# First full version of the DLRM tower: hand-synchronised five-engine pipeline with split-precision pairwise interaction, look-ahead gathers and an interleaved three-layer MLP

A Trainium2 kernel in raw Bass, reviewed for correctness before it was run.

## The reference

~~~python
import numpy as np
import jax
import jax.numpy as jnp
def _softmax(x, axis=-1):
    return jax.nn.softmax(x, axis=axis)
def _gelu(x):
    return jax.nn.gelu(x, approximate=True)
def _silu(x):
    return jax.nn.silu(x)
def _sigmoid(x):
    return jax.nn.sigmoid(x)
def _layernorm(x, axis=-1, eps=1e-05):
    m = jnp.mean(x, axis=axis, keepdims=True)
    v = jnp.var(x, axis=axis, keepdims=True)
    return (x - m) / jnp.sqrt(v + eps)
def _scatter_add(tgt, idx, src, axis=0):
    return tgt.at[idx].add(src)
def _segment_sum(src, seg, n):
    return jax.ops.segment_sum(src, seg, n)
kernel_name = 'mk_dlrm_tower_d1_rec_r8_17b2c2'
def setup_inputs(seed: int=0):
    np.random.seed(seed)
    _w = jnp.asarray
    def _rec_inputs():
        import jax
        import jax.numpy as jnp
        _tk = jax.random.key(seed)
        dense_ctx = jax.random.normal(jax.random.fold_in(_tk, 190), (2048, 16), jnp.float32)
        ids = jnp.stack([jax.random.randint(jax.random.fold_in(_tk, 200 + f), (2048,), 0, v, jnp.int32) for f, v in enumerate([1000, 125000, 12500, 1250, 12500, 125000, 1000, 12500, 125000, 1000, 1000, 1250, 12500, 12500, 1250, 1000, 1250, 12500, 1250, 12500, 1000, 1000, 1000, 12500, 1250, 1250, 1250, 1000, 1250, 1000, 1000, 1000])], axis=1)
        tbl_0 = 0.05 * jax.random.normal(jax.random.fold_in(_tk, 500 + 0), (1000, 64), jnp.float32)
        tbl_1 = 0.05 * jax.random.normal(jax.random.fold_in(_tk, 500 + 1), (125000, 64), jnp.float32)
        tbl_2 = 0.05 * jax.random.normal(jax.random.fold_in(_tk, 500 + 2), (12500, 64), jnp.float32)
        tbl_3 = 0.05 * jax.random.normal(jax.random.fold_in(_tk, 500 + 3), (1250, 64), jnp.float32)
        tbl_4 = 0.05 * jax.random.normal(jax.random.fold_in(_tk, 500 + 4), (12500, 64), jnp.float32)
        tbl_5 = 0.05 * jax.random.normal(jax.random.fold_in(_tk, 500 + 5), (125000, 64), jnp.float32)
        tbl_6 = 0.05 * jax.random.normal(jax.random.fold_in(_tk, 500 + 6), (1000, 64), jnp.float32)
        tbl_7 = 0.05 * jax.random.normal(jax.random.fold_in(_tk, 500 + 7), (12500, 64), jnp.float32)
        tbl_8 = 0.05 * jax.random.normal(jax.random.fold_in(_tk, 500 + 8), (125000, 64), jnp.float32)
        tbl_9 = 0.05 * jax.random.normal(jax.random.fold_in(_tk, 500 + 9), (1000, 64), jnp.float32)
        tbl_10 = 0.05 * jax.random.normal(jax.random.fold_in(_tk, 500 + 10), (1000, 64), jnp.float32)
        tbl_11 = 0.05 * jax.random.normal(jax.random.fold_in(_tk, 500 + 11), (1250, 64), jnp.float32)
        tbl_12 = 0.05 * jax.random.normal(jax.random.fold_in(_tk, 500 + 12), (12500, 64), jnp.float32)
        tbl_13 = 0.05 * jax.random.normal(jax.random.fold_in(_tk, 500 + 13), (12500, 64), jnp.float32)
        tbl_14 = 0.05 * jax.random.normal(jax.random.fold_in(_tk, 500 + 14), (1250, 64), jnp.float32)
        tbl_15 = 0.05 * jax.random.normal(jax.random.fold_in(_tk, 500 + 15), (1000, 64), jnp.float32)
        tbl_16 = 0.05 * jax.random.normal(jax.random.fold_in(_tk, 500 + 16), (1250, 64), jnp.float32)
        tbl_17 = 0.05 * jax.random.normal(jax.random.fold_in(_tk, 500 + 17), (12500, 64), jnp.float32)
        tbl_18 = 0.05 * jax.random.normal(jax.random.fold_in(_tk, 500 + 18), (1250, 64), jnp.float32)
        tbl_19 = 0.05 * jax.random.normal(jax.random.fold_in(_tk, 500 + 19), (12500, 64), jnp.float32)
        tbl_20 = 0.05 * jax.random.normal(jax.random.fold_in(_tk, 500 + 20), (1000, 64), jnp.float32)
        tbl_21 = 0.05 * jax.random.normal(jax.random.fold_in(_tk, 500 + 21), (1000, 64), jnp.float32)
        tbl_22 = 0.05 * jax.random.normal(jax.random.fold_in(_tk, 500 + 22), (1000, 64), jnp.float32)
        tbl_23 = 0.05 * jax.random.normal(jax.random.fold_in(_tk, 500 + 23), (12500, 64), jnp.float32)
        tbl_24 = 0.05 * jax.random.normal(jax.random.fold_in(_tk, 500 + 24), (1250, 64), jnp.float32)
        tbl_25 = 0.05 * jax.random.normal(jax.random.fold_in(_tk, 500 + 25), (1250, 64), jnp.float32)
        tbl_26 = 0.05 * jax.random.normal(jax.random.fold_in(_tk, 500 + 26), (1250, 64), jnp.float32)
        tbl_27 = 0.05 * jax.random.normal(jax.random.fold_in(_tk, 500 + 27), (1000, 64), jnp.float32)
        tbl_28 = 0.05 * jax.random.normal(jax.random.fold_in(_tk, 500 + 28), (1250, 64), jnp.float32)
        tbl_29 = 0.05 * jax.random.normal(jax.random.fold_in(_tk, 500 + 29), (1000, 64), jnp.float32)
        tbl_30 = 0.05 * jax.random.normal(jax.random.fold_in(_tk, 500 + 30), (1000, 64), jnp.float32)
        tbl_31 = 0.05 * jax.random.normal(jax.random.fold_in(_tk, 500 + 31), (1000, 64), jnp.float32)
        _rk = jax.random.fold_in(_tk, 7)
        W_top1 = 0.0441942 * jax.random.normal(jax.random.fold_in(_tk, 801), (512, 512), jnp.float32)
        W_top2 = 0.0441942 * jax.random.normal(jax.random.fold_in(_tk, 802), (512, 256), jnp.float32)
        W_top3 = 0.0625 * jax.random.normal(jax.random.fold_in(_tk, 803), (256, 1), jnp.float32)
        b_top1 = jnp.zeros((512,), jnp.float32)
        b_top2 = jnp.zeros((256,), jnp.float32)
        return (dense_ctx, ids, tbl_0, tbl_1, tbl_2, tbl_3, tbl_4, tbl_5, tbl_6, tbl_7, tbl_8, tbl_9, tbl_10, tbl_11, tbl_12, tbl_13, tbl_14, tbl_15, tbl_16, tbl_17, tbl_18, tbl_19, tbl_20, tbl_21, tbl_22, tbl_23, tbl_24, tbl_25, tbl_26, tbl_27, tbl_28, tbl_29, tbl_30, tbl_31, W_top1, b_top1, W_top2, b_top2, W_top3)
    dense_ctx, ids, tbl_0, tbl_1, tbl_2, tbl_3, tbl_4, tbl_5, tbl_6, tbl_7, tbl_8, tbl_9, tbl_10, tbl_11, tbl_12, tbl_13, tbl_14, tbl_15, tbl_16, tbl_17, tbl_18, tbl_19, tbl_20, tbl_21, tbl_22, tbl_23, tbl_24, tbl_25, tbl_26, tbl_27, tbl_28, tbl_29, tbl_30, tbl_31, W_top1, b_top1, W_top2, b_top2, W_top3 = _rec_inputs()
    def _L0_rec_setup():
        import jax, jax.numpy as jnp
        import numpy as np
        B = 256
        NUM_FIELDS = 32
        EMBED = 64
        P = NUM_FIELDS * (NUM_FIELDS - 1) // 2
        _ROW, _COL = np.triu_indices(NUM_FIELDS, k=1)
        ROW_IDX = jnp.asarray(_ROW, dtype=jnp.int32)
        COL_IDX = jnp.asarray(_COL, dtype=jnp.int32)
        key = jax.random.key(seed)
        k1, k2 = jax.random.split(key)
        emb_inputs = jax.random.normal(k1, (B, NUM_FIELDS, EMBED), dtype=jnp.float32)
        fan_in = P * EMBED
        fan_out = EMBED
        std = float(np.sqrt(2.0 / (fan_in + fan_out)))
        kernel = jax.random.normal(k2, (EMBED, P, EMBED), dtype=jnp.float32) * std
        return {'emb_inputs': emb_inputs, 'kernel': kernel}
    _L0_rec_all = _L0_rec_setup()
    _L0_rec_in = {k: v for k, v in _L0_rec_all.items() if k in ('kernel',)}
    del _L0_rec_all
    return {'dense_ctx': dense_ctx, 'ids': ids, 'tbl_0': tbl_0, 'tbl_1': tbl_1, 'tbl_2': tbl_2, 'tbl_3': tbl_3, 'tbl_4': tbl_4, 'tbl_5': tbl_5, 'tbl_6': tbl_6, 'tbl_7': tbl_7, 'tbl_8': tbl_8, 'tbl_9': tbl_9, 'tbl_10': tbl_10, 'tbl_11': tbl_11, 'tbl_12': tbl_12, 'tbl_13': tbl_13, 'tbl_14': tbl_14, 'tbl_15': tbl_15, 'tbl_16': tbl_16, 'tbl_17': tbl_17, 'tbl_18': tbl_18, 'tbl_19': tbl_19, 'tbl_20': tbl_20, 'tbl_21': tbl_21, 'tbl_22': tbl_22, 'tbl_23': tbl_23, 'tbl_24': tbl_24, 'tbl_25': tbl_25, 'tbl_26': tbl_26, 'tbl_27': tbl_27, 'tbl_28': tbl_28, 'tbl_29': tbl_29, 'tbl_30': tbl_30, 'tbl_31': tbl_31, 'W_top1': W_top1, 'b_top1': b_top1, 'W_top2': W_top2, 'b_top2': b_top2, 'W_top3': W_top3, 'L0_rec_kernel': _L0_rec_in['kernel']}
def reference(dense_ctx, ids, tbl_0, tbl_1, tbl_2, tbl_3, tbl_4, tbl_5, tbl_6, tbl_7, tbl_8, tbl_9, tbl_10, tbl_11, tbl_12, tbl_13, tbl_14, tbl_15, tbl_16, tbl_17, tbl_18, tbl_19, tbl_20, tbl_21, tbl_22, tbl_23, tbl_24, tbl_25, tbl_26, tbl_27, tbl_28, tbl_29, tbl_30, tbl_31, W_top1, b_top1, W_top2, b_top2, W_top3, L0_rec_kernel):
    import jax
    import jax.numpy as jnp
    def _L0_rec_ref(emb_inputs, kernel):
        import jax, jax.numpy as jnp
        import numpy as np
        B = 256
        NUM_FIELDS = 32
        EMBED = 64
        P = NUM_FIELDS * (NUM_FIELDS - 1) // 2
        _ROW, _COL = np.triu_indices(NUM_FIELDS, k=1)
        ROW_IDX = jnp.asarray(_ROW, dtype=jnp.int32)
        COL_IDX = jnp.asarray(_COL, dtype=jnp.int32)
        p = emb_inputs[:, ROW_IDX]
        q = emb_inputs[:, COL_IDX]
        return jnp.einsum('bne,hne,bnh->bn', p, kernel, q)
    e = jnp.stack([tbl_0[ids[:, 0]], tbl_1[ids[:, 1]], tbl_2[ids[:, 2]], tbl_3[ids[:, 3]], tbl_4[ids[:, 4]], tbl_5[ids[:, 5]], tbl_6[ids[:, 6]], tbl_7[ids[:, 7]], tbl_8[ids[:, 8]], tbl_9[ids[:, 9]], tbl_10[ids[:, 10]], tbl_11[ids[:, 11]], tbl_12[ids[:, 12]], tbl_13[ids[:, 13]], tbl_14[ids[:, 14]], tbl_15[ids[:, 15]], tbl_16[ids[:, 16]], tbl_17[ids[:, 17]], tbl_18[ids[:, 18]], tbl_19[ids[:, 19]], tbl_20[ids[:, 20]], tbl_21[ids[:, 21]], tbl_22[ids[:, 22]], tbl_23[ids[:, 23]], tbl_24[ids[:, 24]], tbl_25[ids[:, 25]], tbl_26[ids[:, 26]], tbl_27[ids[:, 27]], tbl_28[ids[:, 28]], tbl_29[ids[:, 29]], tbl_30[ids[:, 30]], tbl_31[ids[:, 31]]], axis=1)
    z = _L0_rec_ref(e, L0_rec_kernel)
    z = z.reshape(z.shape[0], -1)
    h = jnp.concatenate([z, dense_ctx], axis=1)
    h = jnp.maximum(h @ W_top1 + b_top1, 0.0)
    h = jnp.maximum(h @ W_top2 + b_top2, 0.0)
    y = h @ W_top3
    return y
_drawn_inputs = setup_inputs
def setup_inputs(seed=0):
    import zlib
    import numpy as np
    out = dict(_drawn_inputs(seed))
    spreads = {'b_top1': (0.0, 0.1), 'b_top2': (0.0, 0.1)}
    factors = {'tbl_0': 8.0,
     'tbl_1': 8.0,
     'tbl_2': 8.0,
     'tbl_3': 8.0,
     'tbl_4': 8.0,
     'tbl_5': 8.0,
     'tbl_6': 8.0,
     'tbl_7': 8.0,
     'tbl_8': 8.0,
     'tbl_9': 8.0,
     'tbl_10': 8.0,
     'tbl_11': 8.0,
     'tbl_12': 8.0,
     'tbl_13': 8.0,
     'tbl_14': 8.0,
     'tbl_15': 8.0,
     'tbl_16': 8.0,
     'tbl_17': 8.0,
     'tbl_18': 8.0,
     'tbl_19': 8.0,
     'tbl_20': 8.0,
     'tbl_21': 8.0,
     'tbl_22': 8.0,
     'tbl_23': 8.0,
     'tbl_24': 8.0,
     'tbl_25': 8.0,
     'tbl_26': 8.0,
     'tbl_27': 8.0,
     'tbl_28': 8.0,
     'tbl_29': 8.0,
     'tbl_30': 8.0,
     'tbl_31': 8.0,
     'L0_rec_kernel': 8.0}
    for name, (base, spread) in spreads.items():
        noise = np.random.default_rng([zlib.crc32(name.encode()), seed]).standard_normal(out[name].shape)
        drawn = base * np.exp(spread * noise) if base else spread * noise
        out[name] = jnp.asarray(drawn.astype(out[name].dtype))
    for name, factor in factors.items():
        out[name] = (out[name] * factor).astype(out[name].dtype)
    return out
~~~

## The kernel

A first version; none has passed the check yet.

The kernel gathers 32 embedding rows per sample, forms the 496 bilinear pair interactions and runs the top MLP, 128 samples per tile and two tiles per loop body. Embeddings and the interaction kernel are each split into a float32r high part and a remainder. These are stacked on the two partition halves, so two float32r matmuls (`eA` and the half-swapped `eB`) recover nearly full fp32 products. Gathers, index loads, casts and transposes for the next tile run during the current tile, and the MLP of earlier tiles is threaded between interaction slots. All ordering is by explicit semaphores, with the first and last bodies peeled around a `Fori` loop.

~~~python
from contextlib import ExitStack
import concourse.bass as bass
from concourse import mybir
ALU = mybir.AluOpType
ACT = mybir.ActivationFunctionType
AX_X = mybir.AxisListType.X
F32 = mybir.dt.float32
F32R = mybir.dt.float32r
I32 = mybir.dt.int32
U32 = mybir.dt.uint32
P = 128
BANK = 512
QF = 4
SLOT = 16
PRING = 4
ACT_PAIRS = 6
def first_pair(i, fields):
    return i * (fields - 1) - i * (i - 1) // 2
def plan(fields):
    pairs = fields * (fields - 1) // 2
    half = SLOT // 2
    sizes = [SLOT] * (pairs // SLOT - 1) + [half, half]
    assert sum(sizes) == pairs and len(sizes) % PRING == 0
    slots, n = [], 0
    for size in sizes:
        segs, m = [], n
        while m < n + size:
            i = max(r for r in range(fields - 1) if first_pair(r, fields) <= m)
            w = min(first_pair(i + 1, fields), n + size) - m
            segs.append((i, i + 1 + m - first_pair(i, fields), m, w))
            m += w
        slots.append((n, size, segs))
        n += size
    return slots
def dlrm_tower(nc, dense, ids, tables, W1, b1, W2, b2, W3, KT, out):
    B, DC = dense.shape
    NF = len(tables)
    D = tables[0].shape[1]
    H1, H2 = W2.shape
    TILES = B // P
    BODIES = TILES // 2
    NP = NF * (NF - 1) // 2
    QUADS = NF // QF
    KC = W1.shape[0] // P
    M1, M2 = H1 // P, H2 // P
    PB = 2 * P
    HB = BANK // D
    SLOTS = plan(NF)
    NS = len(SLOTS)
    assert NP + DC == KC * P and M1 == KC and D == P // 2 and TILES % 2 == 0
    first_use = [min(s for s, (_, _, g) in enumerate(SLOTS) if any(x[0] // QF == q for x in g)) for q in range(QUADS)]
    last_use = [max(s for s, (_, _, g) in enumerate(SLOTS) if any(x[0] // QF == q for x in g)) for q in range(QUADS)]
    ERING = 4
    TR_AT = {1: (0, 2), 3: (0, 3), 8: (0, 4), 14: (0, 5), 20: (0, 6), 24: (0, 7), 27: (1, 0), 30: (1, 1)}
    CAST_AT = {4: (0, 4), 10: (0, 5), 16: (0, 6), 20: (0, 7), 23: (1, 0), 26: (1, 1), 29: (1, 2), 31: (1, 3)}
    for s, (ahead, q) in TR_AT.items():
        before = q + QUADS * ahead - ERING
        assert before < 0 or s >= last_use[before]
        assert s < first_use[q] + NS * ahead
    Z_AT = 4
    L1_AT = {8 + n: (n // 2, n % 2) for n in range(2 * M1)}
    L2_AT = {18 + n: (n // 2, n % 2) for n in range(2 * M2)}
    L3_AT = 25
    EVAC_AT = {6: 0, 13: 1, 17: 2, 23: 3, 27: 4}
    BATCHES = 6
    ctx = ExitStack()
    with ctx:
        def sb(name, shape, dt):
            return ctx.enter_context(nc.sbuf_tensor(name, shape, dt))
        def sem(name):
            return ctx.enter_context(nc.semaphore(name))
        kst = sb("kst", [P, NP * D], F32R)
        E = sb("E", [P, 2, NF, D], F32)
        nat = sb("nat", [P, 2, QF, 2, D], F32R)
        eA = sb("eA", [P, ERING, QF, P], F32R)
        eB = sb("eB", [P, ERING, QF, P], F32R)
        prod = sb("prod", [P, PRING, SLOT * D], F32)
        z = sb("z", [P, 2, KC * P], F32)
        acts = sb("acts", [P, (KC + M1 + M2) * PB], F32)
        zT = acts[:, 0:KC * PB].rearrange("p (k b) -> p k b", k=KC)
        h1T = acts[:, KC * PB:(KC + M1) * PB].rearrange("p (k b) -> p k b", k=M1)
        h2T = acts[:, (KC + M1) * PB:].rearrange("p (k b) -> p k b", k=M2)
        raw = acts[0:D, 0:2 * SLOT * D].rearrange("p (r c) -> p r c", r=2)
        w1 = sb("w1", [P, KC, H1], F32)
        w2 = sb("w2", [P, M1, H2], F32)
        w3 = sb("w3", [P, M2], F32)
        b1c = sb("b1c", [P, M1], F32)
        b2c = sb("b2c", [P, M2], F32)
        ident = sb("ident", [P, P], F32)
        identr = sb("identr", [P, P], F32R)
        idx = sb("idx", [P, 2, NF], I32)
        y = sb("y", [1, PB], F32)
        T = ctx.enter_context(nc.psum_tensor("T", [P, 2, SLOT * D], F32))
        psE = ctx.enter_context(nc.psum_tensor("psE", [P, BANK], F32))
        psM = ctx.enter_context(nc.psum_tensor("psM", [P, 2, BANK], F32))
        idx_in = [sem(f"idx_in{u}") for u in range(2)]
        gathered = [[sem(f"gathered{u}_{q}") for q in range(QUADS)] for u in range(2)]
        dense_in = [sem(f"dense_in{u}") for u in range(2)]
        weights_in = sem("weights_in")
        k_in = [sem(f"k_in{r}") for r in range(2)]
        kh_done = sem("kh_done")
        k_done = sem("k_done")
        ident_0 = sem("ident_0")
        ident_1 = sem("ident_1")
        identr_done = sem("identr_done")
        cast_done = sem("cast_done")
        low_done = sem("low_done")
        e_transposed = sem("e_transposed")
        a_done = sem("a_done")
        b_done = [sem(f"b_done{r}") for r in range(ERING)]
        t_ready = sem("t_ready")
        mult_done = sem("mult_done")
        dve_reduced = sem("dve_reduced")
        act_reduced = sem("act_reduced")
        mlp_pe = sem("mlp_pe")
        mlp_act = sem("mlp_act")
        y_out = sem("y_out")
        def share(size):
            return size - ACT_PAIRS * size // SLOT
        def bodies(eng, body):
            body(0, True, False)
            with eng.Fori(1, BODIES - 1) as b:
                body(b, False, False)
            body(BODIES - 1, False, True)
        def ordinal(b, batch):
            return (b - 1) * BATCHES + 1 + batch
        def z_read(b, u):
            return ordinal(b, 5) + 1 if u == 0 else ordinal(b + 1, 0) + 1
        block = ctx.enter_context(nc.Block())
        @block.sync
        def _(sp):
            def load_k(c):
                n, size, _ = SLOTS[c]
                if c >= 2:
                    sp.wait_ge(k_done, c - 1)
                sp.dma_start(raw[:, c % 2, 0:size * D], KT[:, n * D:(n + size) * D]).then_inc(k_in[c % 2], 16)
            def load_idx(t, u):
                sp.dma_start(idx[:, u, :], ids[bass.ts(t, P), :]).then_inc(idx_in[u], 16)
            def load_dense(t, u):
                sp.dma_start(z[:, u, NP:NP + DC], dense[bass.ts(t, P), :]).then_inc(dense_in[u], 16)
            def swap_halves(Q, r):
                sp.wait_ge(a_done, Q + 1)
                sp.dma_start(eB[0:D, r].bitcast(F32), eA[D:P, r].bitcast(F32)).then_inc(b_done[r], 16)
                sp.dma_start(eB[D:P, r].bitcast(F32), eA[0:D, r].bitcast(F32)).then_inc(b_done[r], 16)
            def store_y(b):
                sp.wait_ge(mlp_act, ordinal(b, 4) + 1)
                sp.dma_start(out[:, bass.ts(b - 1, PB)], y[:, :]).then_inc(y_out, 16)
            load_idx(0, 0)
            load_k(0)
            load_k(1)
            load_idx(1, 1)
            load_dense(0, 0)
            load_dense(1, 1)
            swap_halves(0, 0)
            swap_halves(1, 1)
            def body(b, first, last):
                for u in range(2):
                    t = 2 * b + u
                    for s in range(NS):
                        if first and u == 0 and s + 2 < NS:
                            load_k(s + 2)
                            if s == 2:
                                sp.dma_start(w1[:, :, :], W1.rearrange("(k p) m -> p k m", p=P)).then_inc(weights_in, 16)
                                sp.dma_start(w2[:, :, :], W2.rearrange("(k p) m -> p k m", p=P)).then_inc(weights_in, 16)
                                sp.dma_start(w3[:, :], W3).then_inc(weights_in, 16)
                                sp.dma_start(b1c[:, :], b1).then_inc(weights_in, 16)
                                sp.dma_start(b2c[:, :], b2).then_inc(weights_in, 16)
                        if s == 10 and not (first and u == 0) and not (last and u == 1):
                            sp.wait_ge(mlp_pe, z_read(b - 1 + u, 1 - u))
                            load_dense(t + 1, 1 - u)
                            sp.wait_ge(mult_done, NS * (t - 1) + 2)
                            load_idx(t + 1, 1 - u)
                        if s in TR_AT:
                            ahead, q = TR_AT[s]
                            if not (last and u == 1 and ahead):
                                swap_halves(QUADS * (t + ahead) + q, q % ERING)
                        if u == 0 and s == 29 and not first:
                            store_y(b)
            bodies(sp, body)
            store_y(BODIES)
            sp.wait_ge(y_out, 16 * BODIES)
        @block.gpsimd
        def _(pool):
            def gather(b, u, q):
                for f in range(QF * q, QF * q + QF):
                    nc.gpsimd.indirect_dma_start(
                        out=E[:, u, f, :], out_offset=None, in_=tables[f],
                        in_offset=bass.IndirectOffsetOnAxis(ap=idx[:, u, f:f + 1].bitcast(U32), axis=0),
                    ).then_inc(gathered[u][q], 16)
            def low(Q, u, q):
                pool.wait_ge(cast_done, Q + 1)
                nc.gpsimd.tensor_tensor(nat[:, q % 2, :, 1, :], E[:, u, QF * q:QF * q + QF, :],
                                        nat[:, q % 2, :, 0, :].bitcast(F32), ALU.subtract).then_inc(low_done, 1)
            nc.gpsimd.memset(ident[:, :], 0.0).then_inc(ident_0, 1)
            pool.wait_ge(idx_in[0], 16)
            gather(0, 0, 0)
            pool.wait_ge(ident_0, 1)
            nc.gpsimd.affine_select(out=ident[:, :], in_=ident[:, :], compare_op=ALU.not_equal, fill=1.0,
                                    base=0, pattern=[[-1, P]], channel_multiplier=1).then_inc(ident_1, 1)
            gather(0, 0, 1)
            low(0, 0, 0)
            for q in range(2, QUADS):
                gather(0, 0, q)
                if q == 2:
                    low(1, 0, 1)
            def body(b, first, last):
                for u in range(2):
                    t = 2 * b + u
                    more = not (last and u == 1)
                    def ahead(q):
                        if more:
                            gather(b, 1 - u, q)
                    low(QUADS * t + 2, u, 2)
                    low(QUADS * t + 3, u, 3)
                    if more:
                        pool.wait_ge(idx_in[1 - u], 16 * (b + 1 + u))
                        if not (first and u == 0):
                            pool.wait_ge(mult_done, NS * t)
                    for q in range(4, QUADS):
                        ahead(2 * (q - 4))
                        ahead(2 * (q - 4) + 1)
                        low(QUADS * t + q, u, q)
                    if more:
                        low(QUADS * (t + 1), 1 - u, 0)
                        low(QUADS * (t + 1) + 1, 1 - u, 1)
            bodies(pool, body)
        @block.scalar
        def _(act):
            def cast_k(c):
                n, size, _ = SLOTS[c]
                act.wait_ge(k_in[c % 2], 16 * (c // 2 + 1))
                nc.scalar.activation(kst[0:D, n * D:(n + size) * D], raw[:, c % 2, 0:size * D],
                                     ACT.Copy).then_inc(kh_done, 1)
            def cast(Q, b, u, q, start=False):
                act.wait_ge(gathered[u][q], 16 * QF * (b + 1))
                if not start:
                    act.wait_ge(e_transposed, Q - 1)
                nc.scalar.activation(nat[:, q % 2, :, 0, :], E[:, u, QF * q:QF * q + QF, :],
                                     ACT.Copy).then_inc(cast_done, 1)
            def evacuate_quad(Q, q):
                act.wait_ge(e_transposed, Q + 1)
                fields = min(QF, NF - 1 - QF * q)
                nc.scalar.activation(eA[:, q % ERING, 0:fields, :],
                                     psE[:, 0:fields * P].rearrange("p (f b) -> p f b", b=P),
                                     ACT.Copy).then_inc(a_done, 1)
            def mlp_evacuate(b, batch):
                act.wait_ge(mlp_pe, ordinal(b, batch) + 1)
                bank = psM[:, 1 if batch in (1, 3) else 0, :]
                halves = bank.rearrange("p (m b) -> p m b", m=2)
                if batch in (0, 5):
                    u = 1 if batch == 0 else 0
                    last = nc.scalar.activation(zT[:, :, u * P:(u + 1) * P],
                                                bank.rearrange("p (k b) -> p k b", k=KC), ACT.Copy)
                elif batch in (1, 2):
                    for m in range(2):
                        mm = 2 * (batch - 1) + m
                        last = nc.scalar.activation(h1T[:, mm, :], halves[:, m, :], ACT.Relu, bias=b1c[:, mm:mm + 1])
                elif batch == 3:
                    for m in range(M2):
                        last = nc.scalar.activation(h2T[:, m, :], halves[:, m, :], ACT.Relu, bias=b2c[:, m:m + 1])
                else:
                    last = nc.scalar.activation(y[:, :], bank[0:1, 0:PB], ACT.Copy)
                last.then_inc(mlp_act, 1)
            def reduce(t, u, s):
                n, size, _ = SLOTS[s]
                act.wait_ge(mult_done, NS * t + s + 1)
                for m in range(share(size), size):
                    x = prod[:, s % PRING, m * D:(m + 1) * D]
                    last = nc.scalar.activation(x, x, ACT.Copy, accum_out=z[:, u, n + m:n + m + 1])
                last.then_inc(act_reduced, 1)
            cast_k(0)
            cast_k(1)
            cast(0, 0, 0, 0, start=True)
            cast(1, 0, 0, 1, start=True)
            evacuate_quad(0, 0)
            cast(2, 0, 0, 2)
            evacuate_quad(1, 1)
            cast(3, 0, 0, 3)
            def body(b, first, last):
                for u in range(2):
                    t = 2 * b + u
                    more = not (last and u == 1)
                    for s in range(NS):
                        if s in TR_AT:
                            ahead, q = TR_AT[s]
                            if more or not ahead:
                                evacuate_quad(QUADS * (t + ahead) + q, q)
                        if first and u == 0 and s + 2 < NS:
                            cast_k(s + 2)
                        if s in CAST_AT:
                            ahead, q = CAST_AT[s]
                            if more or not ahead:
                                bb, uu = (b, u) if not ahead else (b, 1) if u == 0 else (b + 1, 0)
                                cast(QUADS * (t + ahead) + q, bb, uu, q)
                        if s in EVAC_AT and u == 0 and not first:
                            if EVAC_AT[s] == 4:
                                act_y(b)
                            mlp_evacuate(b, EVAC_AT[s])
                        if u == 1 and s == 6:
                            if first:
                                act.wait_ge(k_done, NS)
                                act.wait_ge(weights_in, 5 * 16)
                            mlp_evacuate(b, 5)
                        if s == 0 and not (first):
                            act.wait_ge(mlp_pe, z_read(b - 1, u))
                        reduce(t, u, s)
            def act_y(b):
                if isinstance(b, int) and b == 1:
                    return
                act.wait_ge(y_out, 16 * (b - 1))
            bodies(act, body)
            for batch in range(5):
                if batch == 4:
                    act_y(BODIES)
                mlp_evacuate(BODIES, batch)
        @block.vector
        def _(dve):
            def low_k(c):
                n, size, _ = SLOTS[c]
                cols = slice(n * D, (n + size) * D)
                dve.wait_ge(kh_done, c + 1)
                nc.vector.tensor_tensor(kst[D:P, cols], raw[:, c % 2, 0:size * D], kst[0:D, cols].bitcast(F32),
                                        ALU.subtract).then_inc(k_done, 1)
            def multiply(t, u, s, first):
                n, size, segs = SLOTS[s]
                dve.wait_ge(t_ready, NS * t + s + 1)
                if not (first and u == 0 and s < PRING):
                    dve.wait_ge(act_reduced, NS * t + s - PRING + 1)
                    dve.wait_ge(dve_reduced, NS * t + s - PRING + 1)
                for i, j, m, w in segs:
                    c = (m - n) * D
                    last = nc.vector.tensor_tensor(prod[:, s % PRING, c:c + w * D], T[:, s % 2, c:c + w * D],
                                                   E[:, u, j:j + w, :].rearrange("p f h -> p (f h)"), ALU.mult)
                last.then_inc(mult_done, 1)
            def reduce(t, u, s):
                n, size, _ = SLOTS[s]
                k = share(size)
                dve.wait_ge(mult_done, NS * t + s + 1)
                nc.vector.tensor_reduce(z[:, u, n:n + k], prod[:, s % PRING, 0:k * D].rearrange("p (n h) -> p n h", h=D),
                                        AX_X, ALU.add).then_inc(dve_reduced, 1)
            low_k(0)
            low_k(1)
            dve.wait_ge(ident_1, 1)
            nc.vector.tensor_copy(identr[:, :], ident[:, :]).then_inc(identr_done, 1)
            def body(b, first, last):
                for u in range(2):
                    t = 2 * b + u
                    for s in range(NS):
                        if s == 0:
                            for q in range(QUADS):
                                dve.wait_ge(gathered[u][q], 16 * QF * (b + 1))
                        if first and u == 0 and s + 2 < NS:
                            low_k(s + 2)
                        multiply(t, u, s, first)
                        if s == 1 and not first:
                            dve.wait_ge(mlp_pe, z_read(b - 1, u))
                        if s >= 1:
                            reduce(t, u, s - 1)
                    reduce(t, u, NS - 1)
            bodies(dve, body)
        @block.tensor
        def _(pe):
            def transpose_quad(Q, q):
                pe.wait_ge(low_done, Q + 1)
                if not (isinstance(Q, int) and Q == 0):
                    pe.wait_ge(a_done, Q)
                for f in range(min(QF, NF - 1 - QF * q)):
                    last = nc.tensor.transpose(psE[:, f * P:(f + 1) * P].bitcast(F32R),
                                               nat[:, q % 2, f, :, :].rearrange("p a h -> p (a h)"), identr[:, :])
                last.then_inc(e_transposed, 1)
            def products(t, s, first):
                n, size, segs = SLOTS[s]
                if first:
                    pe.wait_ge(k_done, s + 1)
                for q in range(QUADS):
                    if first_use[q] == s:
                        pe.wait_ge(b_done[q % ERING], 32 * (QUADS // ERING * t + q // ERING + 1))
                if not (first and s < 2):
                    pe.wait_ge(mult_done, NS * t + s - 1)
                for i, j, m, w in segs:
                    while w:
                        c = m - n
                        k = min(w, HB - c % HB)
                        o = T[:, s % 2, c * D:(c + k) * D]
                        rhs = kst[:, m * D:(m + k) * D]
                        nc.tensor.matmul(o, eA[:, i // QF % ERING, i % QF, :], rhs, start=True, stop=False)
                        last = nc.tensor.matmul(o, eB[:, i // QF % ERING, i % QF, :], rhs, start=False, stop=True)
                        m += k
                        w -= k
                last.then_inc(t_ready, 1)
            def transpose_z(t, u, b, batch):
                pe.wait_ge(dve_reduced, NS * (t + 1))
                pe.wait_ge(act_reduced, NS * (t + 1))
                pe.wait_ge(dense_in[u], 16 * (b + 1 if u == 0 else b))
                o = ordinal(b, batch)
                if not (isinstance(o, int) and o == 0):
                    pe.wait_ge(mlp_act, o)
                for k in range(KC):
                    last = nc.tensor.transpose(psM[:, 0, k * P:(k + 1) * P], z[:, u, k * P:(k + 1) * P], ident[:, :])
                last.then_inc(mlp_pe, 1)
            def layer(o, w, src, m, half, blocks):
                for k in range(half * blocks // 2, (half + 1) * blocks // 2):
                    last = nc.tensor.matmul(o, w[:, k, m * P:(m + 1) * P], src[:, k, :], start=(k == 0), stop=(k == blocks - 1))
                return last
            def layer1(b, m, half):
                if m == 0 and half == 0:
                    pe.wait_ge(mlp_act, ordinal(b, 1))
                last = layer(psM[:, 1 - m // 2, (m % 2) * PB:(m % 2 + 1) * PB], w1, zT, m, half, KC)
                if m % 2 and half:
                    last.then_inc(mlp_pe, 1)
            def layer2(b, m, half):
                if m == 0 and half == 0:
                    pe.wait_ge(mlp_act, ordinal(b, 3))
                last = layer(psM[:, 1, m * PB:(m + 1) * PB], w2, h1T, m, half, M1)
                if m == M2 - 1 and half:
                    last.then_inc(mlp_pe, 1)
            def layer3(b):
                pe.wait_ge(mlp_act, ordinal(b, 4))
                for k in range(M2):
                    last = nc.tensor.matmul(psM[0:1, 0, 0:PB], w3[:, k:k + 1], h2T[:, k, :], start=(k == 0), stop=(k == M2 - 1))
                last.then_inc(mlp_pe, 1)
            pe.wait_ge(identr_done, 1)
            transpose_quad(0, 0)
            transpose_quad(1, 1)
            def body(b, first, last):
                for u in range(2):
                    t = 2 * b + u
                    more = not (last and u == 1)
                    for s in range(NS):
                        products(t, s, first and u == 0)
                        if s in TR_AT:
                            ahead, q = TR_AT[s]
                            if more or not ahead:
                                transpose_quad(QUADS * (t + ahead) + q, q)
                        if u == 0 and not first:
                            if s == Z_AT:
                                transpose_z(t - 1, 1, b, 0)
                            if s in L1_AT:
                                layer1(b, *L1_AT[s])
                            if s in L2_AT:
                                layer2(b, *L2_AT[s])
                            if s == L3_AT:
                                layer3(b)
                        if u == 1 and s == Z_AT:
                            if first:
                                pe.wait_ge(weights_in, 5 * 16)
                            transpose_z(t - 1, 0, b, 5)
            bodies(pe, body)
            transpose_z(TILES - 1, 1, BODIES, 0)
            for m in range(M1):
                for half in range(2):
                    layer1(BODIES, m, half)
            for m in range(M2):
                for half in range(2):
                    layer2(BODIES, m, half)
            layer3(BODIES)
def kernel(**inputs):
    import numpy as np
    import concourse.bacc as bacc
    from concourse.bass_utils import run_bass_kernel_spmd
    nc = bacc.Bacc("TRN2", target_bir_lowering=False, num_devices=1)
    arrays = {}
    def given(name, a):
        a = np.ascontiguousarray(a)
        arrays[name] = a
        return nc.dram_tensor(name, a.shape, mybir.dt.from_np(a.dtype), kind="ExternalInput").ap()
    fields = inputs["ids"].shape[1]
    args = [given(n, inputs[n]) for n in ("dense_ctx", "ids")]
    args.append([given(f"tbl_{f}", inputs[f"tbl_{f}"]) for f in range(fields)])
    args += [given("W_top1", inputs["W_top1"]), given("b_top1", np.asarray(inputs["b_top1"]).reshape(-1, P).T),
             given("W_top2", inputs["W_top2"]), given("b_top2", np.asarray(inputs["b_top2"]).reshape(-1, P).T),
             given("W_top3", np.asarray(inputs["W_top3"]).reshape(-1, P).T)]
    k = np.asarray(inputs["L0_rec_kernel"])
    args.append(given("K_T", k.transpose(2, 1, 0).reshape(k.shape[2], -1)))
    batch = inputs["ids"].shape[0]
    out = nc.dram_tensor("y_out_dram", (1, batch), F32, kind="ExternalOutput").ap()
    dlrm_tower(nc, *args, out)
    r = run_bass_kernel_spmd(nc, [arrays], core_ids=[0])
    return r.results[0]["y_out_dram"].reshape(batch, 1)
~~~

## The check

The check is the build for the chip, then a run in the instruction-level simulator with its race detector on. The run must end, and the outputs must be finite and agree with the reference within bounds. The ways it can end:

A. it passes
B. a data race: two accesses to the same memory (SBUF, PSUM or DRAM) that nothing orders, a PSUM bank conflict among them
C. a semaphore race: a wait that different increments can meet, or an increment or clear that is not ordered with a wait and can change what the wait sees
D. deadlock or hang: instructions wait on each other for ever, whether the build finds the cycle, the simulator stops, or the run times out
E. NaN or inf turns up in an output or on the way
F. wrong values: finite, but they differ from the reference by more than the check allows
G. a read of memory that was never written or still holds another tile's data, or an access out of bounds
H. the build refuses the kernel: no space, an operand or instruction that the hardware rules do not allow, or a check of the builder such as low-precision accumulation
I. the chip stops the program with an error

## The review, before the run

**Plan and space.** `plan(32)` gives 30 slots of 16 pairs and two of 8, so NS = 32. The last slots using quads 0 to 5 are 7, 13, 19, 23, 26 and 29, so every `TR_AT` assert holds. SBUF comes to about 209,200 bytes per partition, under the roughly 208 KiB that the Trainium skill's SBUF page calls usable. PSUM takes 4 + 1 + 2 = 7 banks.

**Buffers found ordered.**
- `T`: `pe.wait_ge(mult_done, NS * t + s - 1)` frees the half used by slot s-2. Each start/stop pair closes before the next starts in its bank.
- `psE`: PE waits `a_done >= Q`, and ACT waits `e_transposed >= Q + 1`.
- `nat`: `cast` waits `e_transposed >= Q - 1`; `low` follows `cast_done`.
- `eA`/`eB`: `swap_halves` waits `a_done`. PE waits 32·(2t + q//4 + 1) on `b_done` before first use, and so before the transpose that leads to reuse.
- `prod`: the multiply waits both reduce counters four slots back, and `reduce` waits `mult_done` even on the same engine.
- `raw`: `load_k` waits `k_done >= c - 1`. The overlay by `zT`/`h1T` waits `k_done >= NS`.
- `E` reuse: `mult_done >= NS * t` covers DVE directly, and ACT and Pool readers through the transposes.
- `z`: `z_read` matches the `mlp_pe` ordinals, which start at 0 for body 0, batch 5.

**Numerics.** hi·hi + lo·lo plus lo·hi + hi·lo is the full product. The pair order matches `triu_indices`.

**Tile 0.** The SP, ACT, PE, DVE and Pool orders are consistent. The gather for tile 1 needs only `idx_in[1] >= 16`, which the prologue's `load_idx(1, 1)` meets.

**Tile 1 (b = 0, u = 1), least trusted: the SP queue order against Pool's index wait.**

Pool runs `low(10)` and `low(11)`, then `pool.wait_ge(idx_in[1 - u], 16 * (b + 1 + u))`. This is `idx_in[0] >= 32`. Only after it come the first gathers for tile 2 and then `low(12)`.

`idx_in[0]` has 16 from the prologue's `load_idx(0, 0)`. The second 16 comes only from `load_idx(t + 1, 1 - u)` under `if s == 10` in SP's tile 1, since tile 0 is excluded by `not (first and u == 0)`.

To reach s = 10, SP must pass s = 8. There `TR_AT[8] = (0, 4)` makes it run `swap_halves(12, 0)`, which begins with `sp.wait_ge(a_done, Q + 1)`, that is `a_done >= 13`. The chain from there is:
- The 13th `a_done` is ACT's `evacuate_quad(12)`, which waits `e_transposed >= 13`.
- The 13th `e_transposed` is PE's `transpose_quad(12)`, which waits `low_done >= 13`.
- The 13th `low_done` is Pool's `low(12)`, placed after the wait for `idx_in[0] >= 32`.

So SP waits on ACT, ACT on PE, PE on Pool and Pool on a load behind SP's own wait. The skill's "DMA: Bandwidth & Descriptors" page says semaphore waits happen on the issuing sequencer before dispatch, so the s = 10 load cannot overtake the s = 8 wait. `cast(12)` at ACT's s = 4 can complete, and tile 0's work drains, but neither supplies an index increment. No other engine increments `idx_in`.

The wait guarding `load_idx`, `mult_done >= NS * (t - 1) + 2`, would already be met early in tile t. The position at s = 10 is therefore the obstacle, not that condition. Issuing the load before SP's s = 8 swap, or putting Pool's `low(8t+4)` ahead of the index wait, would break this cycle.

**Remaining doubt.** `eB` feeds float32r matmuls but is written by a DMA bitcast to F32, which a builder check on float32r producers might refuse. No race was found in the part that runs before the stall.

Chances: A 1%, B 2%, C 1%, D 86%, E 0.5%, F 1%, G 1%, H 7%, I 0.5%.

Forecast: D.

## The result

The version deadlocked.

~~~text
DeadlockException: Deadlock detected!
simulate(): machine quiescent with 17 timeline(s) still parked — deadlock:
  core 0 I-1543: parked on SemWait { wait: SyncWait { sync_type: semaphore, id: 130, ant_name: Some("e_transposed"), wait_mode: sem_ge_imm, wait_value: Some(13), wait_reg: None }, receive_overhead_ns: 8 }
  core 0 I-1545: parked on DeviceAcquire { device: Engine { engine: Activation, component: WAIT_STAGE }, role: OTHER, parts: DeviceParts { mask: 65535, mode: 0 } }
  core 0 I-1546: parked on DeviceAcquire { device: Engine { engine: Activation, component: WAIT_STAGE }, role: OTHER, parts: DeviceParts { mask: 65535, mode: 0 } }
  core 0 I-1547: parked on DeviceAcquire { device: Engine { engine: Activation, component: WAIT_STAGE }, role: OTHER, parts: DeviceParts { mask: 65535, mode: 0 } }
  core 0 I-1548: parked on DeviceAcquire { device: Engine { engine: Activation, component: WAIT_STAGE }, role: OTHER, parts: DeviceParts { mask: 65535, mode: 0 } }
  core 0 I-1549: parked on DeviceAcquire { device: Engine { engine: Activation, component: WAIT_STAGE }, role: OTHER, parts: DeviceParts { mask: 65535, mode: 0 } }
  core 0 I-1550: parked on DeviceAcquire { device: Engine { engine: Activation, component: ISSUE_QUEUE }, role: OTHER, parts: DeviceParts { mask: 65535, mode: 0 } }
  core 0 I-1550: parked on DeviceAcquire { device: Engine { engine: Activation, component: WAIT_STAGE }, role: OTHER, parts: DeviceParts { mask: 65535, mode: 0 } }
  core 0 I-160: parked on SemWait { wait: SyncWait { sync_type: semaphore, id: 131, ant_name: Some("a_done"), wait_mode: sem_ge_imm, wait_value: Some(13), wait_reg: None }, receive_overhead_ns: 0 }
  core 0 I-3378: parked on SemWait { wait: SyncWait { sync_type: semaphore, id: 136, ant_name: Some("t_ready"), wait_mode: sem_ge_imm, wait_value: Some(42), wait_reg: None }, receive_overhead_ns: 11 }
  core 0 I-5024: parked on SemWait { wait: SyncWait { sync_type: semaphore, id: 129, ant_name: Some("low_done"), wait_mode: sem_ge_imm, wait_value: Some(13), wait_reg: None }, receive_overhead_ns: 12 }
  core 0 I-611: parked on SemWait { wait: SyncWait { sync_type: semaphore, id: 100, ant_name: Some("idx_in0"), wait_mode: sem_ge_imm, wait_value: Some(32), wait_reg: None }, receive_overhead_ns: 8 }
  Core 0: PE waits for PL, PL waits for SP, SP waits for ACT, ACT waits for PE.
  The program has branches, so an instruction said to be still to come may never run.
[cut]
~~~

## The repair

A later version passed the same check. Against the failing version:

~~~diff
--- before.py
+++ after.py
@@ -168,8 +168,9 @@
                         if s == 10 and not (first and u == 0) and not (last and u == 1):
                             sp.wait_ge(mlp_pe, z_read(b - 1 + u, 1 - u))
                             load_dense(t + 1, 1 - u)
-                            sp.wait_ge(mult_done, NS * (t - 1) + 2)
-                            load_idx(t + 1, 1 - u)
+                        if s == 26 and not last:
+                            sp.wait_ge(mult_done, NS * t + 1)
+                            load_idx(t + 2, u)
                         if s in TR_AT:
                             ahead, q = TR_AT[s]
                             if not (last and u == 1 and ahead):
@@ -211,11 +212,11 @@
                         if more:
                             gather(b, 1 - u, q)
                     low(QUADS * t + 2, u, 2)
-                    low(QUADS * t + 3, u, 3)
                     if more:
                         pool.wait_ge(idx_in[1 - u], 16 * (b + 1 + u))
                         if not (first and u == 0):
                             pool.wait_ge(mult_done, NS * t)
+                    low(QUADS * t + 3, u, 3)
                     for q in range(4, QUADS):
                         ahead(2 * (q - 4))
                         ahead(2 * (q - 4) + 1)
~~~

## Which parts matter

Each of these was run through the same check:

- only the part of the repair at lines 171 to 172 (from `sp.wait_ge(mult_done, NS * (t - 1) + 2)`) of the failing version: passed the check
- only the part of the repair at lines 214 to 214 (from `low(QUADS * t + 3, u, 3)`) of the failing version: deadlocked, as before
- only the part of the repair at lines 219 to 219 (from `for q in range(4, QUADS):`) of the failing version: failed with a data race ("RaceCondition: Single-core race (core 0) / WRITE(nat) without proper synchronization with prior op WRITE(nat) which is Pool instruction #43, but this WRITE is only synchronized with Pool instructions through #21. / Prior Instruction I-496 :  PL TensorTensor wait:S[cast_done]>=4 out=[dt.float32r@nat_set+576:[[1024, 128], [128, 4], [1, 64]]] in=[dt.float32@E_set+768:[[4096, 128], [1, 256]], dt.float32@nat_set+512:[[1024, 128], [128, 4], [1, 64]]] op=AluOpType.subtract  update:S[low_done]++1")

## Why

**The lines.** Four waits close a ring in tile 1 (b = 0, u = 1), and each holder sits in code order behind its own wait.

- **SP.** The trip s = 8 comes before the trip s = 10. At s = 8, `TR_AT` gives (0, 4), so SP runs `swap_halves(8 * 1 + 4, 0)`, which begins with `sp.wait_ge(a_done, Q + 1)`, that is 13. `load_idx(t + 1, 1 - u)` stands under `if s == 10`, two trips later.
- **ACT.** `evacuate_quad(12, 4)` comes first in ACT's s = 8 trip, before `reduce(t, u, s)`. It waits for `e_transposed` 13, and only after that does it raise `a_done` to 13.
- **PE.** After `products(1, 8, ...)`, `transpose_quad(12, 4)` waits for `low_done` 13. Only after that does it raise `e_transposed`.
- **Pool.** After `low(10)` and `low(11)` it meets `pool.wait_ge(idx_in[1 - u], 16 * (b + 1 + u))`, that is `idx_in[0] >= 32`. `low(12)`, which would raise `low_done` to 13, comes after that wait.

`idx_in[0]` holds 16 from the prologue's `load_idx(0, 0)`. Tile 0 adds nothing at s = 10 because of `not (first and u == 0)`. The second 16 can come only from SP's s = 10 in tile 1, behind the s = 8 wait.

**The message.** All four values are printed: `e_transposed` 13, `a_done` 13, `low_done` 13 and `idx_in0` 32. The tool names the same ring: "PE waits for PL, PL waits for SP, SP waits for ACT, ACT waits for PE."

The vector engine is a victim. It waits for `t_ready` 42 = 32 + 9 + 1, the multiply of slot 9, and PE stopped after slot 8, at 41. The printed Activation entries held at WAIT_STAGE and ISSUE_QUEUE name no semaphore of their own, which fits work queued behind the `e_transposed` wait.

**What cures it.** The replacement at lines 171 to 172 passed the check alone. It issues `load_idx(t + 2, u)` in tile t at s = 26, so the indices for tile 2 leave SP during tile 0.

By then SP has passed the swaps of tile 0 up to quad 7. The index waits ahead of their `low` calls are `idx_in[0] >= 16` and `idx_in[1] >= 16`, which the prologue supplies. From tile 1 on, Pool's index wait in tile t is met by a load issued in tile t - 1, so this ring is gone for every trip.

The new guard `sp.wait_ge(mult_done, NS * t + 1)` also protects the index buffer. The first multiply of tile t follows the vector engine's waits on all `gathered[u][q]`, so the gathers have finished reading `idx[:, u, :]`. `not last` keeps tiles past the end from being loaded.

**What does not matter.** Moving `low(QUADS * t + 3, u, 3)` is no part of the cure.

- Deleting the early call alone still deadlocked. It leaves the late index load in place and also drops one `low` per tile.
- Adding the later call alone raced. `low(3)` then runs twice on one slot of `nat`, and the second call's `cast_done >= 4` wait is already met and does not order it after the first. The prior write in the report has that wait value.
- The two halves of the move together, without the index change, were not run. By reading, `low(11)` would also fall behind the index wait, and the ring would close earlier, at SP's s = 3.

The evidence does not show why the repair moved that call. Nor does it show whether the deletion-only run stopped on the same four waits, since its message is not printed.

## On a chip

Yes, it would hang on a chip too: the four waits are unsatisfiable by the code's own order, whatever the timing. The Trainium skill's page "Debugging Trainium Hangs" lists an unsatisfiable set of semaphore waits as a cause of hangs; no chip run is shown.

## The review in hindsight

The forecast was right, and so was the mechanism. The deciding step was to count `idx_in[0]`: 16 from the prologue, and the next 16 "only from `load_idx(t + 1, 1 - u)` under `if s == 10`". The review then asked what SP must pass to get there.

The chain it wrote, `a_done >= 13`, `e_transposed >= 13`, `low_done >= 13` and `idx_in[0] >= 32`, is all in the tool's message. It also noted that the guard on `mult_done` was already satisfied, which isolated the position of the load as the fault.

Its first suggested cure, issuing the load before SP's s = 8 swap, goes in the direction of the repair, which moves the load a tile earlier still. Its second, putting `low(8t+4)` ahead of the index wait, is not run. The repair's own move of a `low` call goes the other way and plays no part. The doubt it left open, a build refusal over `eB`, did not come true. No real flaw stands out.

## What to carry to other kernels

In a hand-synchronised pipeline with look-ahead, take each prefetch wait and find the one instruction that supplies the increment. Then list every wait the issuing queue must pass before reaching it. If any of those waits depends, through other engines, on work placed after the prefetch wait, the ring is closed whatever the guards say. Check the first trip where the prologue's supply has run out: here tile 0 drew on prologue loads and tile 1 was the first to need one from the loop. When a repair has several parts, run each alone; here the part that moved the index load passed alone, and neither of the other two did.
